# A change to a kernel

A Trainium2 kernel in Tile. Each change is traced through the code before it is run; then its result is given, and at the end why.

## The inputs

From the reference program:

~~~python
kernel_name = 'mk_gnn_preln_d2_gnn_r8_570a43'
~~~

The reference program's inputs, by name, type and shape:

~~~text
x: float32 [6250, 160]
src: int32 [100000]
dst: int32 [100000]
edge_attr_16: float32 [100000, 16]
edge_attr_4: float32 [100000, 4]
node_vec1: float32 [6250, 1]
L0_gnn_wm000: float32 [64, 1, 64]
L0_gnn_wm011: float32 [64, 1, 32]
L0_gnn_wm101: float32 [32, 1, 32]
L0_gnn_wm110: float32 [32, 1, 64]
L0_gnn_lm0: float32 [64, 64]
L0_gnn_lm1: float32 [32, 32]
L0_gnn_wu000: float32 [64, 64, 64]
L0_gnn_wu011: float32 [64, 32, 32]
L0_gnn_wu101: float32 [32, 64, 32]
L0_gnn_wu110: float32 [32, 32, 64]
L0_gnn_lu0: float32 [64, 64]
L0_gnn_lu1: float32 [32, 32]
L1_gnn_W_ss: float32 [64, 64]
L1_gnn_W_sv: float32 [64, 32]
L1_gnn_W_vs: float32 [32, 32]
L1_gnn_W_vv: float32 [32, 64]
L1_gnn_W_rad: float32 [160, 16]
L1_gnn_b_rad: float32 [160]
L1_gnn_L_s: float32 [64, 64]
L1_gnn_L_v: float32 [32, 32]
~~~

## The kernel

This version passes the check below. Parts that the changes do not touch are left out, as marked.

~~~python
import itertools
import math
from contextlib import ExitStack, nullcontext
import numpy as np
import concourse.bass as bass
import concourse.tile as tile
from concourse import mybir
from concourse.ap import dram_disjoint_views
from concourse.masks import make_identity
from concourse._compat import with_exitstack
F32 = mybir.dt.float32
I32 = mybir.dt.int32
# ... lines 13 to 15 left out
OP = mybir.AluOpType
PSUM = bass.MemoryType.PSUM
DRAM = bass.MemoryType.DRAM
P = 128
M0, M1 = 64, 32
V = 3 * M1
F = M0 + V
NT = 3
GB = 6
NTAB = 4
AHEAD = 3
WT = 12
BW = 25
WP = 2
NBIN = 256
CAP = 512
DW = 24
GN = 500
GP = 512
NV = 16
CW = 4
EPS = 1e-5
def pad_row(n):
    return n + P
@with_exitstack
def gnn_kernel(ctx: ExitStack, tc: tile.TileContext, a: dict, out: bass.AP):
    nc = tc.nc
    x = a["x"]
    N = x.shape[0]
    ET = a["src"].shape[1]
    E = ET * P
    T1W = F + M1 + 3 * M0
    oC1, oS1, oB1 = 0, M1, M1 + F
    ROWS = -(-(N + P + 1) // P) * P
    const = ctx.enter_context(tc.tile_pool(name="const", bufs=1))
    dram = ctx.enter_context(tc.tile_pool(name="dram", bufs=1, space=DRAM))
    T1 = dram.tile([ROWS, T1W], F32, name="T1")
    T0 = dram.tile([N + DW, 5 * F], F32, name="T0s")
# ... lines 54 to 59 stand in the diff
    agg = [dram.tile([ROWS, F], F32, name=f"wagg{j}") for j in range(2)]
    ident = const.tile([P, P], F32, name="ident")
    make_identity(nc, ident)
    zero = const.tile([P, 644], F32, name="zero")
    nc.gpsimd.memset(zero, 0.0)
    def weight(pool, name, scales=()):
        src = a[name]
        t = pool.tile(list(src.shape), F32, name="w_" + name)
        nc.scalar.dma_start(t, src)
        for lo, hi, s in scales:
            nc.vector.tensor_scalar_mul(t[:, lo:hi], t[:, lo:hi], s)
        return t
    i3, i2 = 1.0 / math.sqrt(3.0), 1.0 / math.sqrt(2.0)
    c96, c8, c32 = 1.0 / math.sqrt(96.0), 1.0 / 8.0, 1.0 / math.sqrt(32.0)
    def index(pool, n):
        t = pool.tile([P, ET], I32, name=n + "_i")
        nc.sync.dma_start(t, a[n])
        return t
# ... lines 78 to 81 left out
    def iota(name, pattern, base, step, dtype=F32, pool=const):
        t = pool.tile([P] + [c for _, c in pattern], dtype, name=name)
# ... lines 84 to 87 left out
    NB = N // BW
    assert NB * BW == N and NB <= NBIN and ET % WP == 0 and GN % (4 * BW) == 0
# ... lines 90 to 101 left out
    def check(cp, cpp):
# ... lines 103 to 113 left out
        nc.vector.tensor_single_scalar(r2, r, float(BW), op=OP.is_ge)
# ... lines 115 to 120 left out
        ones = []
# ... lines 122 to 180 left out
        nc.vector.scalar_tensor_tensor(bad, dst_f, float(N), bad, op0=OP.is_lt, op1=OP.mult)
# ... lines 182 to 189 left out
        one = cp.tile([P, 1], F32, name="one")
        nc.gpsimd.memset(one, 1.0)
        fp = cpp.tile([1, 3], F32, name="fp", tag="small")
        nc.tensor.matmul(fp, one, tot, start=True, stop=True)
# ... lines 194 to 198 left out
    def norm_relu(pool, xt, dst, bl):
        nb, most = len(bl), bl[0][1]
        mv = pool.tile([P, 4, 2], F32, name="mv")
        st = pool.tile([P, 4, 6], F32, name="st")
        if bl[-1][1] < most:
            nc.gpsimd.memset(mv[:, nb - 1], 0.0)
        for b, (_, rows) in enumerate(bl):
            nc.vector.bn_stats(st[:rows, b], xt[:rows, b])
            nc.vector.bn_aggr(mv[:rows, b], st[:rows, b])
        sd = pool.tile([P, 4], F32, name="sd")
        nc.vector.tensor_scalar_add(sd[:most, :nb], mv[:most, :nb, 1], EPS)
        nc.scalar.activation(sd[:most, :nb], sd[:most, :nb], AF.Sqrt)
        rs = pool.tile([P, 4], F32, name="rs")
        nc.vector.reciprocal(rs[:most, :nb], sd[:most, :nb])
        nm = pool.tile([P, 4], F32, name="nm")
        nc.vector.scalar_tensor_tensor(nm[:most, :nb], mv[:most, :nb, 0], -1.0, rs[:most, :nb],
                                       op0=OP.mult, op1=OP.mult)
        for b, (_, rows) in enumerate(bl):
            nc.scalar.activation(dst[:rows, b], xt[:rows, b], AF.Relu,
                                 bias=nm[:rows, b:b + 1], scale=rs[:rows, b:b + 1])
    def transposed(pool, psum, h, bl, lo, hi, name):
        p = psum.tile([P, 4 * P], F32, name="ptr")
        w = hi - lo
        for b, (c, rows) in enumerate(bl):
            nc.tensor.transpose(p[:w, c:c + rows], h[:rows, b, lo:hi], ident[:rows, :rows])
        t = pool.tile([w, 4 * P], F32, name=name)
        n = sum(bl[-1])
        nc.scalar.copy(t[:, :n], p[:w, :n])
        return t
# ... lines 228 to 233 left out
    def transfer(eng, tab, t, r0, n, store=False):
        f = n // P
        for lo, hi, rows in ((0, f, P), (f, f + 1, n - f * P)):
            if hi > lo and rows:
                d = rows_of(tab, r0 + lo * P, (hi - lo) * rows, rows)
                if store:
                    eng.dma_start(d, t[:rows, lo:hi])
                else:
                    eng.dma_start(t[:rows, lo:hi], d)
    def blocks_of(n):
        return [(c, min(P, n - c)) for c in range(0, n, P)]
    groups = [(r0, min(GN, N - r0)) for r0 in range(0, N, GN)]
    def tables(wp, pool, pt, pm):
        for lo in range(0, 5 * F, 400):
            nc.scalar.dma_start(T0[N:N + DW, lo:lo + 400], zero[:DW, :400])
        for lo in range(N, ROWS, P):
            hi = min(lo + P, ROWS)
# ... lines 251 to 260 left out
        starts = list(range(0, N, 4 * P))
        xts = {}
        def load(g):
            xts[g] = pool.tile([P, 4, F], F32, name="xt", bufs=6)
            transfer(nc.sync, x, xts[g], starts[g], min(4 * P, N - starts[g]))
        for g in range(min(5, len(starts))):
            load(g)
        for g, r0 in enumerate(starts):
# ... lines 269 to 271 left out
            bl = blocks_of(n)
            xt = xts.pop(g)
            h = pool.tile([P, 4, F], F32, name="h")
            norm_relu(pool, xt, h, bl)
            xo = pool.tile([P, 4, F], F32, name="xo")
            for b, (_, rows) in enumerate(bl):
                nc.gpsimd.tensor_tensor(xo[:rows, b], xt[:rows, b], h[:rows, b], op=OP.add)
            transfer(nc.gpsimd, xs, xo, r0, n, store=True)
            ps = pt.tile([P, 4 * P], F32, name="ptr")
            pv = pt.tile([P, 4 * P], F32, name="ptr")
            for b, (c, rows) in enumerate(bl):
                nc.tensor.transpose(ps[:M0, c:c + rows], h[:rows, b, 0:M0], ident[:rows, :rows])
                nc.tensor.transpose(pv[:V, c:c + rows], h[:rows, b, M0:F], ident[:rows, :rows])
            s = pool.tile([M0, 4 * P], F32, name="sT")
            v = pool.tile([V, 4 * P], F32, name="vT")
            nc.vector.tensor_copy(s[:, :n], ps[:M0, :n])
            nc.scalar.copy(v[:, :n], pv[:V, :n])
            parts = [pool.tile([M0, 4 * P], BF16, name=f"s{j}") for j in range(3)]
            rest = pool.tile([M0, 4 * P], F32, name="rest")
            nc.scalar.copy(parts[0][:, :n], ps[:M0, :n])
# ... lines 292 to 297 stand in the diff
                    q, c = divmod(r0 + lo, GN)
                    nc.scalar.dma_start(hT[q, 0:M0, c:c + hi - lo], s[:, lo:hi])
# ... lines 300 to 305 stand in the diff
            for b, (c, rows) in enumerate(bl):
                pp = pm.tile([P, 1024], F32, name="pp")
                nc.tensor.matmul(pp[:rows, 0:160], s[:, c:c + rows], s0, start=True, stop=True)
                nc.tensor.matmul(pp[:rows, 512:896], v[:, c:c + rows], v0, start=True, stop=True)
                nc.vector.tensor_copy(tb[:rows, b, 0:2, 0:M0], pp[:rows, 0:128].rearrange("p (j f) -> p j f", j=2))
                nc.scalar.copy(td[:rows, b, 0:3 * 192].rearrange("p (k c) -> p k c", k=3)[:, :, 0:M1],
                               pp[:rows, None, 128:160].to_broadcast([rows, 3, M1]))
                nc.vector.tensor_copy(tb[:rows, b, 2:5, 0:M0],
                                      pp[:rows, 704:896].rearrange("p (j f) -> p j f", j=3))
                nc.scalar.copy(tb[:rows, b, 0:2, M0:F], pp[:rows, 512:704].rearrange("p (j f) -> p j f", j=2))
            transfer(nc.sync, T0, tt[:, :20 * F].rearrange("p (b c) -> p b c", b=4), r0, n, store=True)
        for t in agg:
            clear(t)
    def scatter():
        with ExitStack() as s:
            wp = s.enter_context(tc.tile_pool(name="sw", bufs=1))
            big = s.enter_context(tc.tile_pool(name="sb", bufs=2))
            pool = s.enter_context(tc.tile_pool(name="se", bufs=3))
            deep = s.enter_context(tc.tile_pool(name="sd", bufs=8))
            pc = s.enter_context(tc.tile_pool(name="spc", bufs=4, space=PSUM))
            pm = s.enter_context(tc.tile_pool(name="spm", bufs=2, space=PSUM))
            bins = iota("bins", [[1, NBIN]], 0, 0, pool=wp)
            binb = wp.tile([P, NBIN], F16, name="binb")
            nc.vector.tensor_copy(binb, bins)
            row = iota("row", [[0, 1]], 0, 1, pool=wp)
            upto = wp.tile([P, P], F16, name="upto")
            every = wp.tile([P, P], F16, name="every")
            nc.vector.tensor_scalar(upto, lane, row, None, op0=OP.is_gt)
            nc.gpsimd.memset(every, 1.0)
            lo_i = wp.tile([P, NBIN], I32, name="lo_i")
            hi_i = wp.tile([P, NBIN], I32, name="hi_i")
# ... lines 337 to 346 left out
            G = 2 * WP
            CB = 4 * G
            blk = None
            for t0 in range(0, ET, G):
# ... lines 351 to 358 left out
                pr = pm.tile([P, G, 256], F32, name="pmsg")
                rec = pool.tile([P, G, F + 1], F32, name="rec")
                pos = pool.tile([P, G], F32, name="pos")
                for w in range(t0 // WP, (t0 + nt) // WP):
                    tw = pool.tile([5 * DW, F], F32, name="tw", bufs=6)
                    at = nc.sync.value_load(pair_i[0:1, w:w + 1], min_val=0, max_val=N - 1) \
                        if blk is None else None
                    if blk is not None:
                        with tc.issue_after(blk):
                            at = nc.sync.value_load(pair_i[0:1, w:w + 1], min_val=0, max_val=N - 1)
                    blk = nc.sync.dma_start(tw, T0[bass.ds(at, DW), :].rearrange("n (j f) -> (n j) f", j=5)).ins
                    o = (w * WP % CB) * P
                    d = pool.tile([5 * DW, WP, P], F32, name="d")
                    nc.vector.scalar_tensor_tensor(d.rearrange("p t e -> p (t e)"), dstb[:, o:o + WP * P],
                                                   pairl[:5 * DW, w:w + 1], attb[:, o:o + WP * P],
                                                   op0=OP.is_equal, op1=OP.mult)
                    for i in range(WP):
                        t = w * WP + i
                        j = t - t0
                        hot = deep.tile([P, NBIN], F16, name="hot")
                        nc.vector.tensor_scalar(hot, binb, qb[:, t:t + 1], None, op0=OP.is_equal)
                        rank = pc.tile([P, NBIN], F32, name="rank")
                        nc.tensor.matmul(rank, every, seen, start=True, stop=False)
                        nc.tensor.matmul(rank, upto, hot, start=False, stop=True)
                        before, seen = seen, deep.tile([P, NBIN], F16, name="seen")
                        nc.vector.tensor_tensor(seen, before, hot, op=OP.add)
                        junk = pool.tile([P, NBIN], F32, name="junk")
                        nc.vector.tensor_tensor_reduce(junk, rank, hot, 1.0, 0.0, OP.mult, OP.add,
                                                       accum_out=pos[:, j:j + 1])
                        nc.tensor.matmul(pr[:, j, :F], d[:, i], tw, start=True, stop=True)
                pos_i = pool.tile([P, G], I32, name="pos_i")
                nc.vector.tensor_copy(pos_i[:, :nt], pos[:, :nt])
                nc.vector.tensor_copy(rec[:, :nt, F], src_f[:, t0:t0 + nt])
                nc.scalar.copy(rec[:, :nt, 0:F], pr[:, :nt, 0:F])
                for j in range(nt):
                    nc.gpsimd.indirect_dma_start(
                        out=views[(t0 + j) % NV][:, :], out_offset=bass.IndirectOffsetOnAxis(ap=pos_i[:, j:j + 1], axis=0),
                        in_=rec[:, j], in_offset=None)
    def update():
        with ExitStack() as s:
            wp = s.enter_context(tc.tile_pool(name="uw", bufs=1))
# ... lines 400 to 408 stand in the diff
            def scaled(name, scale):
                t = weight(wp, name)
                nc.vector.tensor_scalar_mul(t, t, scale)
                return t
            w000 = scaled("f000", f0)
            w110 = scaled("f110", f0 * i3)
            w1 = scaled("f1", f1)
            lu0 = scaled("flu0", c8)
            lu1 = scaled("lu1", c32)
            n0 = weight(wp, "fn0", [(0, 32, i3 * c8 * i2), (32, 96, c8 * i2)])
            n1 = weight(wp, "n1", [(0, 288, i3 * c32 * i2)])
            s1 = wp.tile([P, 28 + M1], F32, name="s1")
            nc.gpsimd.memset(s1, 0.0)
# ... lines 422 to 430 stand in the diff
            nc.gpsimd.iota(node, pattern=[[BW, 4], [1, 32]], base=0, channel_multiplier=0,
                           allow_small_or_imprecise_dtypes=True)
# ... lines 433 to 611 stand in the diff
            gat = s.enter_context(tc.tile_pool(name="wgat", bufs=AHEAD + 2))
            pool = s.enter_context(tc.tile_pool(name="we", bufs=3))
            ep = s.enter_context(tc.tile_pool(name="wep", bufs=2))
            once = s.enter_context(tc.tile_pool(name="wonce", bufs=1))
            pg = s.enter_context(tc.tile_pool(name="wpg", bufs=2, space=PSUM))
            pa = s.enter_context(tc.tile_pool(name="wpa", bufs=2, space=PSUM))
            rad = weight(once, "rad")
            attr = edge_attr(once)
            src_i = index(once, "src")
            CH = 22
            got, blocks = {}, {}
            def gather(u):
                t0, nt = tiles[u]
                got[u] = gat.tile([P, NT, T1W], F32, name="wgot")
                for i in range(nt):
                    nc.gpsimd.indirect_dma_start(
                        out=got[u][:, i], out_offset=None, in_=T1[:, :],
                        in_offset=bass.IndirectOffsetOnAxis(ap=src_i[:, t0 + i:t0 + i + 1], axis=0))
# ... lines 630 to 632 left out
            for u, (t0, nt) in enumerate(tiles):
                if u + AHEAD < len(tiles):
                    gather(u + AHEAD)
                w, first = t0 // WT, t0 % WT
                if not first:
                    acc = pa.tile([P, F], F32, name="acc")
                last = min((w + 1) * WT, ET) - 1
                hot = pool.tile([P, NT, P], F32, name="hot")
                nc.vector.tensor_tensor(hot[:, :nt], lane[:, None, :].to_broadcast([P, nt, P]),
                                        rel[:, t0:t0 + nt, None].to_broadcast([P, nt, P]), op=OP.is_equal)
                q, half = t0 // GB, t0 % GB // NT
                k = q // CH
                if k not in blocks:
                    nq = min(CH, a["attr16"].shape[1] - k * CH)
                    blocks[k] = ep.tile([GB * 16 + 1, CH, P], F32, name="wblk")
# ... lines 648 to 679 left out
    def last():
        with tc.tile_pool(name="fw", bufs=1) as wp, tc.tile_pool(name="f", bufs=3) as pool, \
                tc.tile_pool(name="fp1", bufs=2, space=PSUM) as pt, tc.tile_pool(name="fp2", bufs=2, space=PSUM) as pm:
            ls = weight(wp, "ls", [(0, 64, c8)])
            lv = weight(wp, "lv", [(0, 96, c32)])
            for r0 in range(0, N, 4 * P):
                n = min(4 * P, N - r0)
                bl = blocks_of(n)
                ts = []
# ... lines 689 to 695 left out
                sT = transposed(pool, pt, ts[0], bl, 0, M0, "sT")
                vT = transposed(pool, pt, ts[0], bl, M0, F, "vT")
# ... lines 698 to 703 left out
    def general():
        with ExitStack() as gs:
            const = gs.enter_context(tc.tile_pool(name="gconst", bufs=1))
            keep = gs.enter_context(tc.tile_pool(name="gkeep", bufs=1))
            parts(const, keep)
    def parts(const, keep):
        T0W = 2 * F + M1 + 3 * M0
        T1W = F + M1 + 3 * M0
        oC0, oB0 = 2 * F, 2 * F + M1
        oC1, oB1 = F, F + M1
        NB = -(-N // P)
        NG = -(-NB // 4)
        T0 = dram.tile([ROWS, T0W], F32, name="gT0")
        T1 = dram.tile([ROWS, T1W], F32, name="gT1")
# ... lines 718 to 733 left out
        def norm_relu(pool, xt, dst, nb, rows):
            mv = pool.tile([P, 4, 2], F32, name="mv")
            st = pool.tile([P, 4, 6], F32, name="st")
            for b in range(nb):
                nc.vector.bn_stats(st[:rows, b], xt[:rows, b])
                nc.vector.bn_aggr(mv[:rows, b], st[:rows, b])
            sd = pool.tile([P, 4], F32, name="sd")
            nc.vector.tensor_scalar_add(sd[:rows, :nb], mv[:rows, :nb, 1], EPS)
            nc.scalar.activation(sd[:rows, :nb], sd[:rows, :nb], AF.Sqrt)
            rs = pool.tile([P, 4], F32, name="rs")
            nc.vector.reciprocal(rs[:rows, :nb], sd[:rows, :nb])
            nm = pool.tile([P, 4], F32, name="nm")
            nc.vector.scalar_tensor_tensor(nm[:rows, :nb], mv[:rows, :nb, 0], -1.0, rs[:rows, :nb],
                                           op0=OP.mult, op1=OP.mult)
            for b in range(nb):
                nc.scalar.activation(dst[:rows, b], xt[:rows, b], AF.Relu,
                                     bias=nm[:rows, b:b + 1], scale=rs[:rows, b:b + 1])
        def transposed(pool, psum, h, nb, rows, lo, hi, name, eng):
            p = psum.tile([P, 4 * P], F32, name="ptr")
            w = hi - lo
            for b in range(nb):
                nc.tensor.transpose(p[:w, b * rows:(b + 1) * rows], h[:rows, b, lo:hi],
                                    ident[:rows, :rows])
            t = pool.tile([w, 4 * P], F32, name=name)
            if eng == "v":
                nc.vector.tensor_copy(t[:, :nb * rows], p[:w, :nb * rows])
            else:
                nc.scalar.copy(t[:, :nb * rows], p[:w, :nb * rows])
            return t
        pw = const.tile([P, 1], F32, name="pw")
        pw25 = const.tile([P, 1], F32, name="pw25")
        with tc.tile_pool(name="pwp", bufs=1) as pwp:
# ... lines 766 to 772 left out
        groups = []
# ... lines 774 to 786 left out
        with tc.tile_pool(name="a", bufs=2) as pool, tc.tile_pool(name="ap1", bufs=2, space=PSUM) as pt, \
                tc.tile_pool(name="ap2", bufs=2, space=PSUM) as pm:
# ... lines 789 to 796 left out
                tt = pool.tile([P, 4, T0W], F32, name="tt")
# ... lines 798 to 838 left out
                    got[u] = gat.tile([P, NT, W], F32, name="got")
# ... lines 840 to 920 left out
            wp = s.enter_context(tc.tile_pool(name="wp", bufs=1))
            pool = s.enter_context(tc.tile_pool(name="c", bufs=1))
            two = s.enter_context(tc.tile_pool(name="c2", bufs=2))
            prod = s.enter_context(tc.tile_pool(name="prod", bufs=6))
            py = s.enter_context(tc.tile_pool(name="py", bufs=4, space=PSUM))
            pu = s.enter_context(tc.tile_pool(name="pu", bufs=1, space=PSUM))
            pt = s.enter_context(tc.tile_pool(name="pt", bufs=2, space=PSUM))
# ... lines 928 to 942 left out
            pick = wp.tile([V, V, M1], F32, name="pick")
# ... lines 944 to 953 left out
            s1 = wp.tile([P, 92 + V], F32, name="s1")
# ... lines 955 to 972 left out
                    p = pt.tile([P, 4 * P], F32, name="ptr")
# ... lines 974 to 996 left out
                out0 = pu.tile([P, 4 * P], F32, name="out0")
                out1 = pu.tile([V, 4 * P], F32, name="out1")
# ... lines 999 to 1003 left out
                def second():
                    for pr, o, w in queue.pop(0):
                        left[o] -= 1
                        nc.tensor.matmul(outs[o][:, :cols], w, pr[:, :cols], start=False, stop=left[o] == 0)
# ... lines 1008 to 1012 left out
                        pr = prod.tile([P, 4 * P], F32, name="pr")
# ... lines 1014 to 1022 left out
                u0 = pool.tile([M0, 4 * P], F32, name="u0")
                u1 = pool.tile([V, 4 * P], F32, name="u1")
# ... lines 1025 to 1027 left out
            def back(u0, u1, g, r0, n, nb, rows):
                h = hh[g]
                for b in range(nb):
                    c = slice(b * rows, (b + 1) * rows)
                    p = pt.tile([P, 4 * P], F32, name="ptr")
                    nc.tensor.transpose(p[:rows, 0:M0], u0[:, c], ident[:M0, :M0])
                    nc.tensor.transpose(p[:rows, M0:F], u1[:, c], ident[:V, :V])
                    nc.vector.tensor_add(xh[g][:rows, b], xh[g][:rows, b], p[:rows, 0:F])
                norm_relu(pool, xh[g], h, nb, rows)
                sT = transposed(pool, pt, h, nb, rows, 0, M0, "sT", "s")
                vT = transposed(pool, pt, h, nb, rows, M0, F, "vT", "s")
                tt = pool.tile([P, 4, T1W], F32, name="tt")
                for b in range(nb):
                    c = slice(b * rows, (b + 1) * rows)
                    p = pt.tile([P, 4 * P], F32, name="ptr")
                    for lo, lhs, w in ((0, sT, n0[:, 0:64]), (64, vT, n1[:, 0:96]),
                                       (160, sT, n0[:, 64:96]), (192, vT, n1[:, 96:288])):
                        nc.tensor.matmul(p[:rows, lo:lo + w.shape[1]], lhs[:, c], w, start=True, stop=True)
                    nc.scalar.copy(tt[:rows, b], p[:rows, :T1W])
                nc.sync.dma_start(rows_of(T1, r0, n, rows), tt[:rows, :nb])
# ... lines 1048 to 1058 left out
        with tc.tile_pool(name="f", bufs=3) as pool, tc.tile_pool(name="fp1", bufs=2, space=PSUM) as pt, \
# ... lines 1060 to 1074 left out
    with tc.tile_pool(name="aw", bufs=1) as wp, tc.tile_pool(name="a", bufs=2) as pool, \
            tc.tile_pool(name="ap1", bufs=2, space=PSUM) as pt, tc.tile_pool(name="ap2", bufs=2, space=PSUM) as pm:
        with tc.tile_pool(name="chk", bufs=1) as cp, tc.tile_pool(name="chkp", bufs=1, space=PSUM) as cpp:
# ... lines 1078 to 1115 left out
    nq = -(-nt // GB)
# ... lines 1117 to 1137 left out
    lu0 = np.zeros((M0, P), L0["lu0"].dtype)
# ... lines 1139 to 1163 left out
    back = np.empty_like(perm)
    back[perm] = np.arange(F)
    return np.ascontiguousarray(r.results[0]["out"][:, back])
~~~

## The check

Each version is built for the chip and then run in the instruction-level simulator with its race detector on. The run must end, and the outputs must be finite and agree with the reference within bounds. A version can fail by a data race, a semaphore race, a deadlock, NaN or inf, wrong values, a read of memory that it has not written, or a refusal by the build. The simulator fills memory that was never written with NaN and refuses most reads of bytes that still belong to an earlier tile. Tile gives a tile its slot at its first write; tiles of one tag take their slots in the order in which the code first writes them, while other ready work may be reordered; a deadlock over slots is found when the kernel is built.

## Change 1, to the kernel above

~~~diff
--- before.py
+++ after.py
@@ -54,6 +54,7 @@
     NG = -(-N // GN)
     hT = dram.tile([NG, F, GP], F32, name="hT")
     hX = dram.tile([NG, 3, M0, GP], BF16, name="hX")
+    hV = dram.tile([NG, 3, 2 * M1, GP], BF16, name="hV")
     xs = dram.tile([N, F], F32, name="xs")
     hs = dram.tile([N, F], F32, name="hs")
     msgs = dram.tile([E + CAP, F + 1], F32, name="msgs")
@@ -292,6 +293,12 @@
             nc.gpsimd.tensor_tensor(rest[:, :n], s[:, :n], parts[0][:, :n], op=OP.subtract)
             nc.gpsimd.tensor_copy(parts[1][:, :n], rest[:, :n])
             nc.gpsimd.tensor_tensor(parts[2][:, :n], rest[:, :n], parts[1][:, :n], op=OP.subtract)
+            vparts = [pool.tile([2 * M1, 4 * P], BF16, name=f"v{j}") for j in range(3)]
+            vrest = pool.tile([2 * M1, 4 * P], F32, name="vrest")
+            nc.scalar.copy(vparts[0][:, :n], pv[:2 * M1, :n])
+            nc.vector.tensor_tensor(vrest[:, :n], pv[:2 * M1, :n], vparts[0][:, :n], op=OP.subtract)
+            nc.scalar.copy(vparts[1][:, :n], vrest[:, :n])
+            nc.vector.tensor_tensor(vparts[2][:, :n], vrest[:, :n], vparts[1][:, :n], op=OP.subtract)
             cut = min(GN - r0 % GN, n)
             for lo, hi in ((0, cut), (cut, n)):
                 if hi > lo:
@@ -300,6 +307,7 @@
                     nc.scalar.dma_start(hT[q, M0:F, c:c + hi - lo], v[:, lo:hi])
                     for j in range(3):
                         nc.gpsimd.dma_start(hX[q, j, :, c:c + hi - lo], parts[j][:, lo:hi])
+                        nc.gpsimd.dma_start(hV[q, j, :, c:c + hi - lo], vparts[j][:, lo:hi])
             tt = stage[g % 3]
             tb = tt[:, :20 * F].rearrange("p (b j f) -> p b j f", b=4, j=5)
             td = tt[:, 2 * F + M0:2 * F + M0 + 20 * F].rearrange("p (b c) -> p b c", b=4)
@@ -400,9 +408,10 @@
             pool = s.enter_context(tc.tile_pool(name="u", bufs=1))
             two = s.enter_context(tc.tile_pool(name="u2", bufs=2))
             recs = s.enter_context(tc.tile_pool(name="ur", bufs=3))
-            wide = s.enter_context(tc.tile_pool(name="ux", bufs=5))
-            prod = s.enter_context(tc.tile_pool(name="prod", bufs=8))
-            py = s.enter_context(tc.tile_pool(name="py", bufs=4, space=PSUM))
+            wide = s.enter_context(tc.tile_pool(name="ux", bufs=4))
+            prod = s.enter_context(tc.tile_pool(name="prod", bufs=4))
+            pprod = s.enter_context(tc.tile_pool(name="pprod", bufs=3))
+            py = s.enter_context(tc.tile_pool(name="py", bufs=2, space=PSUM))
             pu = s.enter_context(tc.tile_pool(name="pu", bufs=1, space=PSUM))
             pt = s.enter_context(tc.tile_pool(name="pt", bufs=2, space=PSUM))
             f0, f1 = 1.0 / math.sqrt(5120.0), 1.0 / 64.0
@@ -422,9 +431,11 @@
             for i in range(4):
                 nc.gpsimd.memset(s1[32 * i:32 * i + 32, 28 + i:29 + i], 1.0)
             pick = wp.tile([V, M1, M0], BF16, name="pick")
+            pickv = wp.tile([V, M1, M1], BF16, name="pickv")
             for i in range(3):
                 c = slice(M1 * i, M1 * i + M1)
                 nc.vector.tensor_copy(pick[c], ident[c, c, None].to_broadcast([M1, M1, M0]))
+                nc.vector.tensor_copy(pickv[c], ident[c, c, None].to_broadcast([M1, M1, M1]))
             both = wp.tile([P, M0], F32, name="both")
             nc.vector.tensor_add(both, ident[:, 0:M0], ident[:, M0:P])
             node = wp.tile([P, 4, 32], F32, name="node")
@@ -433,179 +444,277 @@
             nc.gpsimd.memset(node[:, :, BW:], -1.0)
             quad = wp.tile([P, 4, BW], F32, name="quad")
             nc.vector.tensor_copy(quad, ident.rearrange("p (b n) -> p b n", b=4)[:, :, 0:BW])
-            def sums(r0, n, into):
-                blocks = []
-                for q in range(0, n // BW, 4):
-                    b0 = r0 // BW + q
-                    nq = min(4, n // BW - q)
-                    rec = recs.tile([P, 4, 4, F + 1], F32, name="urec")
-                    for b in range(nq):
-                        with tc.issue_after(last[-1]) if last else nullcontext():
-                            at = nc.sync.value_load(start_i[0:1, b0 + b:b0 + b + 1], min_val=0, max_val=E)
-                        last.append(nc.sync.dma_start(rec[:, b], msgs[bass.ds(at, CAP), :]
-                                                      .rearrange("(p i) f -> p i f", i=4)).ins)
+            last = []
+            quads = [(g, q) for g, (_, n) in enumerate(groups) for q in range(0, n // BW, 4)]
+            got = {}
+            def fetch(k):
+                if k >= len(quads):
+                    return
+                g, q = quads[k]
+                b0, nq = groups[g][0] // BW + q, min(4, groups[g][1] // BW - q)
+                got[g, q] = recs.tile([P, 4, 4, F + 1], F32, name="urec")
+                for b in range(nq):
+                    with tc.issue_after(last[-1]) if last else nullcontext():
+                        at = nc.sync.value_load(start_i[0:1, b0 + b:b0 + b + 1], min_val=0, max_val=E)
+                    last.append(nc.sync.dma_start(got[g, q][:, b], msgs[bass.ds(at, CAP), :]
+                                                  .rearrange("(p i) f -> p i f", i=4)).ins)
+            def sums(g, a):
+                r0, n = groups[g]
+                qs = [(q, min(4, n // BW - q)) for q in range(0, n // BW, 4)]
+                hots, ags = [], []
+                def ones(q, nq):
                     rl = two.tile([P, 4, 4], F32, name="rl")
-                    nc.vector.tensor_scalar_add(rl[:, :nq], rec[:, :nq, :, F], -float(b0 * BW))
+                    nc.scalar.activation(rl[:, :nq], got[g, q][:, :nq, :, F], AF.Copy, bias=-float(r0 + q * BW))
                     hot = two.tile([P, 4, 4, 32], F32, name="uhot")
                     nc.vector.tensor_tensor(hot[:, :nq], node[:, :nq, None, :].to_broadcast([P, nq, 4, 32]),
                                             rl[:, :nq, :, None].to_broadcast([P, nq, 4, 32]), op=OP.is_equal)
+                    hots.append(hot)
+                ones(*qs[0])
+                yield
+                for j, (q, nq) in enumerate(qs):
                     p = pt.tile([P, 4 * P], F32, name="ptr")
+                    rec, hot = got.pop((g, q)), hots.pop(0)
                     for i in range(4):
                         for b in range(nq):
                             nc.tensor.matmul(p[32 * b:32 * b + 32, :F], hot[:, b, i], rec[:, b, i, 0:F],
                                              start=i == 0, stop=i == 3, tile_position=(0, 32 * b))
-                    ag = pool.tile([P, 4, P], F32, name="ag", bufs=6)
+                    fetch(quads.index((g, q)) + 3)
+                    yield
                     w = 32 * nq
+                    ag = pool.tile([P, 4, P], F32, name="ag", bufs=5)
                     nc.scalar.copy(ag[:w, 0].rearrange("p (i f) -> p i f", i=2),
                                    p[:w, None, 0:M0].to_broadcast([w, 2, M0]))
                     nc.scalar.copy(ag[:w, 1:].rearrange("p k (i f) -> p k i f", i=4),
                                    p[:w, M0:F].rearrange("p (k f) -> p k f", k=3)[:, :, None]
                                    .to_broadcast([w, 3, 4, M1]))
-                    blocks.append((ag, q * BW, nq))
+                    ags.append(ag)
+                    if j + 1 < len(qs):
+                        ones(*qs[j + 1])
                     yield
-                outs = []
-                for j in range(4):
-                    p = pt.tile([P, 4 * P], F32, name="ptr")
-                    for ag, c, nq in blocks:
-                        nc.tensor.matmul(p[:, c:c + nq * BW], ag[:32 * nq, j],
-                                         quad[:32 * nq, :nq].rearrange("p b n -> p (b n)"), start=True, stop=True)
-                    t = two.tile([P, 4 * P], F32, name=f"a{j}")
-                    nc.scalar.copy(t[:, :n], p[:, :n])
-                    outs.append(t)
-                    yield
-                into.append(outs)
+                for j in range(5):
+                    if j:
+                        nc.scalar.copy(a[:, j - 1, :n], p[:, :n])
+                    if j < 4:
+                        p = pt.tile([P, 4 * P], F32, name="ptr")
+                        for ag, (q, nq) in zip(ags, qs):
+                            nc.tensor.matmul(p[:, q * BW:(q + nq) * BW], ag[:32 * nq, j],
+                                             quad[:32 * nq, :nq].rearrange("p b n -> p (b n)"), start=True, stop=True)
+                        yield
             def loads(g, n):
                 x0 = two.tile([M0, 4 * P], F32, name="x0")
                 nc.sync.dma_start(x0[:, :n], hT[g, 0:M0, :n])
-                x1 = two.tile([V, 4 * P], F32, name="x1")
+                x1 = pool.tile([V, 4 * P], F32, name="x1")
                 nc.sync.dma_start(x1[:, :n], hT[g, M0:F, :n])
                 x1k = two.tile([P, 3, 4 * P], F32, name="x1k")
                 for i in range(4):
                     nc.sync.dma_start(x1k[M1 * i:M1 * i + M1, :, :n],
                                       hT[g, M0:F, :n].rearrange("(k v) n -> v k n", k=3))
                 x3 = two.tile([V, 2, 4 * P], BF16, name="x3")
+                v3 = two.tile([V, 2, 4 * P], BF16, name="v3")
                 for i in range(3):
-                    nc.sync.dma_start(x3[M1 * i:M1 * i + M1, :, :n],
-                                      hX[g, i, :, :n].rearrange("(s u) n -> u s n", s=2))
-                return x0, x1, x1k, x3
-            def rows(g, n, lo):
-                t = wide.tile([P, CW, 4 * P], F32, name="xb")
-                for i in range(4):
-                    src = hT[g, lo:lo + CW * 4, :n].rearrange("(c i) n -> i c n", i=4)
-                    (nc.sync if i % 2 else nc.scalar).dma_start(
-                        t[M1 * i:M1 * i + M1, :, :n], src[i:i + 1].to_broadcast([M1, CW, n]))
-                return t
-            def products(g, n, sides, ag, side):
-                x0, x1, x1k, x3 = sides
-                a0, a1k = ag[0], ag[1:]
-                halves = (slice(0, M0), slice(M0, P))
-                out0 = pu.tile([P, 4 * P], F32, name="out0")
-                out1 = pu.tile([V, 4 * P], F32, name="out1")
-                outs = (out0, out1)
-                nc.tensor.matmul(out0[:M0, :n], lu0, x0[:, :n], start=True, stop=False)
-                nc.tensor.matmul(out1[:, :n], lu1, x1[:, :n], start=True, stop=False)
-                rounds = []
-                for c in range(0, 32, 2):
-                    rounds.append([("x", c + i, a0, 0, halves[i], w000[:, c + i]) for i in range(2)])
-                for c in range(0, 24, 2):
-                    rounds.append([("v", c + i, a1k[(c + i) // 8], 0, halves[i], w110[:, (c + i) % 8])
-                                   for i in range(2)])
-                for c in range(8):
-                    rounds.append([("y", c, k, 1, slice(M1 * k, M1 * k + M1), s1[:, 28 - 4 * c:][:, :M1])
-                                   for k in range(3)])
-                left = {}
-                for r in rounds:
-                    for e in r:
-                        left[e[3], e[4].start] = left.get((e[3], e[4].start), 0) + (2 if e[0] == "y" else 1)
-                fresh = {(0, M0)}
-                queue, xb = [], {}
-                def second():
-                    for pr, o, part, w in queue.pop(0):
+                    c = slice(M1 * i, M1 * i + M1)
+                    nc.sync.dma_start(x3[c, :, :n], hX[g, i, :, :n].rearrange("(s u) n -> u s n", s=2))
+                    nc.sync.dma_start(v3[c, :, :n], hV[g, i, :, :n].rearrange("(s u) n -> u s n", s=2))
+                return x0, x1, x1k, x3, v3
+            halves = (slice(0, M0), slice(M0, P))
+            plan = [((t + 0.5) / 16, "x", 2 * t) for t in range(16)] + \
+                   [((t + 0.5) / 6, "v", 2 * t) for t in range(6)] + \
+                   [((t + 0.6) / 6, "g", 12 + 2 * t) for t in range(6)] + \
+                   [((t + 0.4) / 8, "y", t) for t in range(8)]
+            plan = [(kind, c) for _, kind, c in sorted(plan)]
+            class Group:
+                def __init__(self, g):
+                    self.g = g
+                    self.r0, self.n = groups[g]
+                    self.a = two.tile([P, 4, 4 * P], F32, name="a")
+                    self.side = loads(g, self.n)
+                    self.sums = sums(g, self.a)
+                    self.early = {}
+                    self.begun = False
+                def begin(self):
+                    x0, x1 = self.side[:2]
+                    n = self.n
+                    self.begun = True
+                    self.out0 = pu.tile([P, 4 * P], F32, name="out0")
+                    self.out1 = pu.tile([V, 4 * P], F32, name="out1")
+                    nc.tensor.matmul(self.out0[:M0, :n], lu0, x0[:, :n], start=True, stop=False)
+                    nc.tensor.matmul(self.out1[:, :n], lu1, x1[:, :n], start=True, stop=False)
+                    self.left = {(0, 0): 28, (0, M0): 28, (1, 0): 16, (1, M1): 16, (1, 2 * M1): 16}
+                    self.fresh = {(0, M0)}
+                def repeat(self, c):
+                    lo = M0 + 4 * c
+                    xb = self.early[c] = wide.tile([P, 2, 4 * P], F32, name="xb")
+                    for i in range(4):
+                        src = hT[self.g, lo:lo + 8, :self.n].rearrange("(c i) n -> i c n", i=4)
+                        nc.sync.dma_start(xb[M1 * i:M1 * i + M1, :, :self.n],
+                                          src[i:i + 1].to_broadcast([M1, 2, self.n]))
+                def ahead(self, c):
+                    n = self.n
+                    pr = pprod.tile([P, 2, 4 * P], F32, name="ppr")
+                    nc.gpsimd.tensor_tensor(pr[:, :, :n], self.early[c][:, :, :n],
+                                            self.a[:, 1 + c // 8, None, :n].to_broadcast([P, 2, n]), op=OP.mult)
+                    self.early[c] = pr
+                def first(self, kind, c):
+                    n, a = self.n, self.a
+                    x0, x1, x1k, x3, v3 = self.side
+                    if kind == "g":
+                        return [(self.early.pop(c), 0, [(halves[i], w110[:, (c + i) % 8]) for i in range(2)])]
+                    y = py.tile([P, 2, 4 * P], F32, name="y")
+                    if kind == "y":
+                        for i, (half, rhs) in enumerate(zip(halves, (x0[:, :n], a[halves[1], 0, :n]))):
+                            nc.tensor.matmul(y[:, i, :n], w1[half, c], rhs, start=True, stop=True)
+                        res = []
+                        for i, other in enumerate((a[:, 1:, :n], x1k[:, :, :n])):
+                            pr = prod.tile([P, 3, 4 * P], F32, name="pr")
+                            nc.vector.tensor_tensor(pr[:, :, :n], y[:, i, None, :n].to_broadcast([P, 3, n]), other,
+                                                    op=OP.mult)
+                            res.append((pr, 1, [(slice(M1 * k, M1 * k + M1), s1[:, 28 - 4 * c:][:, :M1])
+                                                for k in range(3)]))
+                        return res
+                    for i in range(2):
+                        if kind == "x":
+                            u = 2 * (c + i)
+                            w, rhs = pick[:, u % M1:u % M1 + 2], x3[:, u // M1, :n]
+                        else:
+                            u = 4 * (c + i)
+                            w, rhs = pickv[:, u % M1:u % M1 + 4], v3[:, u // M1, :n]
+                        nc.tensor.matmul(y[:, i, :n], w.rearrange("p i v -> p (i v)"), rhs, start=True, stop=True)
+                    pr = prod.tile([P, 3, 4 * P], F32, name="pr")
+                    j = 0 if kind == "x" else 1 + c // 8
+                    nc.vector.tensor_tensor(pr[:, :2, :n], y[:, :, :n], a[:, j, None, :n].to_broadcast([P, 2, n]),
+                                            op=OP.mult)
+                    ws = (w000[:, c], w000[:, c + 1]) if kind == "x" else (w110[:, c % 8], w110[:, (c + 1) % 8])
+                    return [(pr, 0, list(zip(halves, ws)))]
+                def second(self, pr, o, parts):
+                    out = (self.out0, self.out1)[o]
+                    for i, (part, w) in enumerate(parts):
                         k = o, part.start
-                        left[k] -= 1
-                        nc.tensor.matmul(outs[o][part, :n], w, pr[:, :n], start=k in fresh, stop=left[k] == 0)
-                        fresh.discard(k)
-                def times(one, other):
-                    pr = prod.tile([P, 4 * P], F32, name="pr")
-                    nc.vector.tensor_tensor(pr[:, :n], one, other, op=OP.mult)
-                    return pr
-                def first(w, rhs):
-                    y = py.tile([P, 4 * P], F32, name="y")
-                    nc.tensor.matmul(y[:, :n], w, rhs, start=True, stop=True)
-                    return y[:, :n]
-                for j, r in enumerate(rounds):
-                    made = []
-                    c = r[0][1]
-                    if r[0][0] == "y":
-                        ys = [first(w1[half, c], rhs[half, :n]) for half, rhs in zip(halves, (x0, a0))]
-                        for y, others in zip(ys, (a1k, [x1k[:, k] for k in range(3)])):
-                            made += [(times(y, others[k][:, :n]), o, part, w) for _, _, k, o, part, w in r]
-                    elif r[0][0] == "x":
-                        ys = [first(pick[:, (2 * e[1]) % M1:][:, :2].rearrange("p i v -> p (i v)"),
-                                    x3[:, 2 * e[1] // M1, :n]) for e in r]
-                        made = [(times(y, e[2][:, :n]),) + e[3:] for y, e in zip(ys, r)]
-                    else:
-                        if c % CW == 0:
-                            xb = rows(g, n, M0 + 4 * c)
-                        made = [(times(xb[:, e[1] % CW, :n], e[2][:, :n]),) + e[3:] for e in r]
-                    queue.append(made)
-                    if len(queue) > 3 or r[0][0] == "y" and len(queue) > 1:
-                        second()
-                        if len(queue) > 1 and r[0][0] != "y":
-                            second()
-                    next(side, None)
+                        self.left[k] -= 1
+                        nc.tensor.matmul(out[part, :self.n], w, pr[:, i, :self.n], start=k in self.fresh,
+                                         stop=self.left[k] == 0)
+                        self.fresh.discard(k)
+                def done(self):
+                    return not any(self.left.values())
+                def back(self):
+                    r0, n = self.r0, self.n
+                    bl = blocks_of(n)
+                    nb, most = len(bl), bl[0][1]
+                    u0 = pool.tile([P, 4 * P], F32, name="u0")
+                    u1 = pool.tile([V, 4 * P], F32, name="u1")
+                    nc.scalar.copy(u0[:, :n], self.out0[:, :n])
+                    nc.scalar.copy(u1[:, :n], self.out1[:, :n])
+                    yield
+                    xo = pool.tile([P, 4, F], F32, name="uxo")
+                    transfer(nc.sync, xs, xo, r0, n)
+                    yield
+                    yield
+                    ps = {}
+                    for b in range(nb + 1):
+                        if b < nb:
+                            c, rows = bl[b]
+                            p = ps[b] = pt.tile([P, 4 * P], F32, name="ptr")
+                            nc.tensor.matmul(p[:rows, 0:M0], u0[:, c:c + rows], both, start=True, stop=True)
+                            nc.tensor.transpose(p[:rows, M0:F], u1[:, c:c + rows], ident[:V, :V])
+                        if b:
+                            rows = bl[b - 1][1]
+                            nc.vector.tensor_add(xo[:rows, b - 1], xo[:rows, b - 1], ps.pop(b - 1)[:rows, 0:F])
+                        yield
+                    transfer(nc.sync, xs, xo, r0, n, store=True)
+                    mv = pool.tile([P, 4, 2], F32, name="mv")
+                    st = pool.tile([P, 4, 6], F32, name="st")
+                    if bl[-1][1] < most:
+                        nc.gpsimd.memset(mv[:, nb - 1], 0.0)
+                    for b, (_, rows) in enumerate(bl):
+                        nc.vector.bn_stats(st[:rows, b], xo[:rows, b])
+                    yield
+                    for b, (_, rows) in enumerate(bl):
+                        nc.vector.bn_aggr(mv[:rows, b], st[:rows, b])
+                    sd = pool.tile([P, 4], F32, name="sd")
+                    nc.vector.tensor_scalar_add(sd[:most, :nb], mv[:most, :nb, 1], EPS)
+                    nc.scalar.activation(sd[:most, :nb], sd[:most, :nb], AF.Sqrt)
+                    yield
+                    yield
+                    rs = pool.tile([P, 4], F32, name="rs")
+                    nc.vector.reciprocal(rs[:most, :nb], sd[:most, :nb])
+                    nm = pool.tile([P, 4], F32, name="nm")
+                    nc.vector.scalar_tensor_tensor(nm[:most, :nb], mv[:most, :nb, 0], -1.0, rs[:most, :nb],
+                                                   op0=OP.mult, op1=OP.mult)
+                    h = pool.tile([P, 4, F], F32, name="uh")
+                    for b, (_, rows) in enumerate(bl):
+                        nc.scalar.activation(h[:rows, b], xo[:rows, b], AF.Relu,
+                                             bias=nm[:rows, b:b + 1], scale=rs[:rows, b:b + 1])
+                    transfer(nc.sync, hs, h, r0, n, store=True)
+                    yield
+                    yield
+                    ts = []
+                    for lo, hi in ((0, M0), (M0, F)):
+                        p = pt.tile([P, 4 * P], F32, name="ptr")
+                        for b, (c, rows) in enumerate(bl):
+                            nc.tensor.transpose(p[:hi - lo, c:c + rows], h[:rows, b, lo:hi], ident[:rows, :rows])
+                        yield
+                        t = pool.tile([hi - lo, 4 * P], F32, name=f"uT{lo}")
+                        nc.scalar.copy(t[:, :n], p[:hi - lo, :n])
+                        ts.append(t)
+                    yield
+                    tt = pool.tile([P, 4, T1W], F32, name="utt")
+                    for b in range(nb + 1):
+                        if b < nb:
+                            c, rows = bl[b]
+                            p = ps[b] = pt.tile([P, 4 * P], F32, name="ptr")
+                            nc.tensor.matmul(p[:rows, 0:96], ts[0][:, c:c + rows], n0, start=True, stop=True)
+                            nc.tensor.matmul(p[:rows, 96:384], ts[1][:, c:c + rows], n1, start=True, stop=True)
+                        if b:
+                            rows = bl[b - 1][1]
+                            nc.scalar.copy(tt[:rows, b - 1], ps.pop(b - 1)[:rows, :T1W])
+                        yield
+                    transfer(nc.sync, T1, tt, r0, n, store=True)
+            eng = mybir.EngineType
+            with tc.manual_schedule(engines={eng.PE, eng.DVE, eng.Activation, eng.Pool}):
+                R = len(plan)
+                due = {4} | {r + i for r in range(5, 30, 5) for i in range(2)} | set(range(30, R))
+                stream = [(g, kind, c) for g in range(len(groups)) for kind, c in plan]
+                rows = [(i, g, c) for i, (g, kind, c) in enumerate(stream) if kind == "g"]
+                early = list(rows)
+                queue, backs, end = [], [], object()
+                def pop():
+                    grp, item = queue.pop(0)
+                    grp.second(*item)
+                    if not any(grp.left.values()):
+                        backs.append(grp.back())
+                        next(backs[-1])
+                for k in range(3):
+                    fetch(k)
+                gs = {0: Group(0)}
+                for _ in gs[0].sums:
+                    pass
+                for i, (g, kind, c) in enumerate(stream):
+                    r = i % R
+                    if r == 4 and g + 1 < len(groups):
+                        gs[g + 1] = Group(g + 1)
+                    while rows and rows[0][0] <= i + 9 and rows[0][1] in gs:
+                        gs[rows[0][1]].repeat(rows.pop(0)[2])
+                    while early and early[0][0] <= i + 4 and early[0][1] == g:
+                        gs[g].ahead(early.pop(0)[2])
+                    if r == 2:
+                        while queue and queue[0][0] is not gs[g]:
+                            pop()
+                        gs[g].begin()
+                    queue += [(gs[g], item) for item in gs[g].first(kind, c)]
+                    while len(queue) > 2 and queue[0][0].begun:
+                        pop()
+                    if r in due and g + 1 < len(groups):
+                        next(gs[g + 1].sums, end)
+                    for _ in range((r not in due) + (kind == "y")):
+                        while backs and next(backs[0], end) is end:
+                            backs.pop(0)
+                    if r == R - 1 and g + 1 < len(groups):
+                        for _ in gs[g + 1].sums:
+                            pass
                 while queue:
-                    second()
-                for _ in side:
-                    pass
-                u0 = pool.tile([P, 4 * P], F32, name="u0")
-                u1 = pool.tile([V, 4 * P], F32, name="u1")
-                nc.scalar.copy(u0[:, :n], out0[:, :n])
-                nc.scalar.copy(u1[:, :n], out1[:, :n])
-                return u0, u1
-            def back(u0, u1, r0, n):
-                bl = blocks_of(n)
-                xo = pool.tile([P, 4, F], F32, name="uxo")
-                transfer(nc.sync, xs, xo, r0, n)
-                for b, (c, rows) in enumerate(bl):
-                    p = pt.tile([P, 4 * P], F32, name="ptr")
-                    nc.tensor.matmul(p[:rows, 0:M0], u0[:, c:c + rows], both, start=True, stop=True)
-                    nc.tensor.transpose(p[:rows, M0:F], u1[:, c:c + rows], ident[:V, :V])
-                    nc.vector.tensor_add(xo[:rows, b], xo[:rows, b], p[:rows, 0:F])
-                    yield
-                transfer(nc.sync, xs, xo, r0, n, store=True)
-                h = pool.tile([P, 4, F], F32, name="uh")
-                norm_relu(pool, xo, h, bl)
-                transfer(nc.sync, hs, h, r0, n, store=True)
-                yield
-                sT = transposed(pool, pt, h, bl, 0, M0, "sT")
-                yield
-                vT = transposed(pool, pt, h, bl, M0, F, "vT")
-                yield
-                tt = pool.tile([P, 4, T1W], F32, name="utt")
-                for b, (c, rows) in enumerate(bl):
-                    p = pt.tile([P, 4 * P], F32, name="ptr")
-                    nc.tensor.matmul(p[:rows, 0:96], sT[:, c:c + rows], n0, start=True, stop=True)
-                    nc.tensor.matmul(p[:rows, 96:384], vT[:, c:c + rows], n1, start=True, stop=True)
-                    nc.scalar.copy(tt[:rows, b], p[:rows, :T1W])
-                    yield
-                transfer(nc.sync, T1, tt, r0, n, store=True)
-            last = []
-            into = []
-            for _ in sums(*groups[0], into):
-                pass
-            sides = loads(0, groups[0][1])
-            rest = iter(())
-            for g, (r0, n) in enumerate(groups):
-                more = []
-                if g + 1 < len(groups):
-                    nxt = loads(g + 1, groups[g + 1][1])
-                    more.append(sums(*groups[g + 1], into))
-                u = products(g, n, sides, into[g], itertools.chain(rest, *more))
-                sides = nxt
-                rest = back(*u, r0, n)
-            for _ in rest:
-                pass
+                    pop()
+                for t in backs:
+                    for _ in t:
+                        pass
     tiles = [(t, min(NT, ET - t)) for t in range(0, ET, NT)]
     def windows():
         with ExitStack() as s:
~~~

### Trace

1. The diff in order.
 - `hV` is a new DRAM tile `[NG,3,64,512]` in BF16.
 - `tables()` gains tags `v0..v2` and `vrest`, read from `pv`, with three stores per piece to `hV`.
 - Pools: `wide` 5→4, `prod` 8→4, new `pprod` 3, `py` 4→2. The tile shapes change too.
 - `pickv` is added.
 - `fetch`/`sums` now prefetch quads, and `a` becomes one `[P,4,512]` tile.
 - `loads` gains `v3`, and `x1` moves to a single slot.
 - `products`/`back` become class `Group` with a flat `stream` under `manual_schedule` on PE, DVE, ACT and Pool.

2. `hV` writes. `pv[:2 * M1, :n]` is rows 0..63 of the transposed vector part; `pv[:V, c:c + rows]` was written for all n columns. The DVE subtract has one PSUM input and one SBUF input, which the Trainium skill's PSUM page allows (at most one tensor input from PSUM). ACT reads PSUM and writes SBUF. No GpSimd instruction touches `pv`; the gpsimd line is only a DMA from SBUF. Both pieces (0,cut) and (cut,n) store all three parts, so every column below a group's n is written.

3. Are the rows in `hV` enough? Kind "v" uses c = 0,2,..,10 plus i, so `u = 4*(c+i)` reaches 44, and four rows end at 47, below 64. The rest, c = 12..23, is kind "g" from `hT` rows M0+48..M0+95. The halves meet exactly.

4. `pickv[32i+u', u, v]` is delta(u,u'). Columns `u%32 : +4` give 4×32 = 128 outputs. With `v3[32i+u', s]` holding part i, row 32s+u', output partition 32i'+v is the sum of three BF16 parts of row u+i'. For c=11: u=44, s=1, columns 12..15. `repeat` places row lo+4c+i at partitions 32i.., the same layout, so `w110[:, c%8]` fits both. The factor is `a[:, 1 + c//8]`, as in the removed `a1k[(c+i)//8]`; c is even, so the pair shares it. Three BF16 parts recover about the fp32 mantissa.

5. PSUM: `y` is `[P,2,512]` F32, 4 KiB, two banks; 2 slots make 4. out0 and out1 take 2, `ptr` takes 2: 8 in all. Each matmul writes `y[:, i, :n]`, n ≤ 500, inside one bank.

6. SBUF in `update`, per partition. Removed: wide 5×8192 + prod 8×2048 = 57344. New: wide 4×4096 + prod 4×6144 + pprod 3×4096 = 53248. `pickv` +2048; `v3` +2×2048; `x1` −2048; one `ag` fewer, −2048. The sum is −2048, plus alignment crumbs, so the stage does not grow. In `tables` the growth is 5 KiB per slot; its total needs left-out lines.

7. Accumulation counts. x: 16 rounds, v: 6, g: 6, so 28 per half of out0. y: 8 rounds × 2 = 16 per 32-row part of out1. `left` holds 28, 28, 16, 16, 16. `lu0` starts rows 0..63; `fresh={(0, M0)}` starts rows 64..127 once; `lu1` starts all 96 rows of out1. Start flags act on different quadrants of the bank, so none clears another's bits.

8. Stream head by keys: x .031, y .05, v .083, x .094, g .1. R = 36. At r=0 the queue grows to 3 and pops to 2. At r=1 y adds two: [last of g−1, x, y, y]. The last item of g−1 pops, its `left` is all zero, and `next(backs[-1])` emits the u0/u1 copies. x of g is not begun, so three items stay. At r=2 `begin()` writes out0 after those copies in program order. v takes a fourth `pr`; four slots hold. In the middle, two queued plus a y's two make four again. No slot wait for `pr` points to a later pop.

9. Does `back(g)` end before `back(g+1)` writes the single-slot `u0`? `due` has 1+10+6 = 17 members; 19 others plus 8 for y give 27 calls per group, about 25 from r=1 on. After its first yield `back` has 2+5+1+2+2+2+1+5 = 20 yields, so 21 calls end it. It ends in time.

10. `sums`: 1 + 2×5 + 4 = 15 yields, 16 calls; `due` offers 17, and the r=R−1 drain closes any rest. Then `a` of g+1 is complete before `ahead` at the next r=0 reads it. `fetch` keeps three quads ahead: slot k+3 opens after the matmuls of k, and `ones(*qs[0])` of g+1 finds its rec fetched by quads 2..4 of g.

11. Can `ptr` with two slots deadlock? `back` writes p1 while p0 is unread, and `sums` may hold a third. The line after p1's write is `tensor_add(... ps.pop(b - 1))` on DVE (or the ACT copy for `utt`). It needs only p0 and earlier work (for the `tensor_add`, the load of `xo` too), none of which follows p1 on PE, so p0's slot frees. `sums` emits its own copy before its next tile. No cycle is found with slots taken from the free pool.

12. `wide`: loaded at i−9, consumed by `ahead` at i−4, g's spaced about six: two alive of four. `ppr`: at most two or three, each released by a pop well before the third successor. `x1` of g+1 is loaded at r=4, after `begin` at r=2 used the old one. `x0`, `x1k`, `x3`, `v3` of g+1 reuse slots of g−1, whose last reads lie before.

13. `first("y")`: `w1[half, c]` with x0 (rows 0..63) and `a[64:128, 0]` start on matching partitions. DVE reads one PSUM input with a broadcast of 3 and one SBUF input. `ahead` on GpSimd reads only SBUF. The ACT Copy with a float bias yields integer differences, exact in fp32. `mv`'s tail block is memset before `bn_aggr`, so rows above 115 hold zeros.

14. Names: `last` and `start_i` stand before `fetch` runs (`start_i` in left-out lines, used before too); `a` is shadowed only locally. `manual_schedule` is a builder call whose rules are not shown.

15. Weighing: no fault is established. The riskiest new access is the `ptr` sharing between `sums` and `back` under fixed engine order, closed by the `ps.pop(b - 1)` reader directly behind each new write. A slot deadlock would be the most likely failure, then space in `tables`. The forecast is that the version passes.

Verdict before the run: it passes the check (chance of passing: 80 in 100).

### Result

The version passed the check. It also gave the right result on a Trainium2 chip.

## Why change 1 passed

A near version produced NaN or inf:

~~~text
NonfiniteError: hV_64 has 32000 nan elements, 100%
~~~

From that version to this one:

~~~diff
--- before.py
+++ after.py
@@ -308,5 +308,5 @@
                     for j in range(3):
                         nc.gpsimd.dma_start(hX[q, j, :, c:c + hi - lo], parts[j][:, lo:hi])
-                    nc.gpsimd.dma_start(hV[q, j, :, c:c + hi - lo], vparts[j][:, lo:hi])
+                        nc.gpsimd.dma_start(hV[q, j, :, c:c + hi - lo], vparts[j][:, lo:hi])
             tt = stage[g % 3]
             tb = tt[:, :20 * F].rearrange("p (b j f) -> p b j f", b=4, j=5)
~~~

The near version breaks at the new DRAM tile `hV`. `loads` reads all three parts of it: `hV[g, i, :, :n]` for i = 0, 1, 2 fills the 32-row bands of `v3`, and the `pickv` matmul contracts over all three bands.

What keeps this right is the indentation of `nc.gpsimd.dma_start(hV[q, j, :, c:c + hi - lo], vparts[j][:, lo:hi])` inside `for j in range(3)`. Every part is stored for both the piece (0, cut) and the piece (cut, n).

In the near version that line stands one level out and runs once per piece, with j left at 2. Parts 0 and 1 are never written.

The message counts 32000 NaN elements, 100% of the access, which is 64 × 500: one part of `2 * M1` rows over a full group of `GN` columns. The reader is likely the `v3` load for i = 0 or 1, which the message does not name.

The deciding rule comes from the check as stated: memory never written holds NaN. The need for three writes comes from the code. The near version on a chip was not run. There the load would return whatever DRAM held, so its values would be undefined.

The trace in hindsight. Step 2 decided it: "Both pieces (0,cut) and (cut,n) store all three parts" is the property that the near version lacks. Step 15 nevertheless ranked the `ptr` sharing as riskiest, not this store.

One count is loose. Step 9's "about 25 from r=1 on" recounts as 26, since r = 0 takes one of the 27 calls; its conclusion stands, as 21 are needed. The other totals recount as given: 17 due entries, 20 yields, 15 `sums` yields, and −2048 bytes.

Steps 6 and 14 rested on things not shown: the `tables` space total and `start_i` in left-out lines, and the rules of the builder call `manual_schedule`. The pass settles that the space fits, that the build finds no slot deadlock and that the schedule is accepted. The chip run gave the right result as well.

To carry over. When a change adds a DRAM staging tile whose parts are written in one loop and read in another, check that the store stands inside the loop over the part index, and count the parts written against the parts read.
